# A change to a kernel

A Trainium2 kernel in raw Bass for eight cores. Each change is traced through the code before it is run; then its result is given, and at the end why.

## The inputs

From the reference program:

~~~python
kernel_name = 'mk_seq_preln_d1_jaxref_1024_f5beac'
def setup_inputs(seed: int = 0):
    np.random.seed(seed)
    _w = jnp.asarray
    def _L0_attn_setup():
        import jax, jax.numpy as jnp
        import numpy as np
        HEADS = 16
        key = jax.random.key(seed)
        k0, k1, k2, k3 = jax.random.split(key, 4)
        B, S, E, D = (4, 2048, 1024, 64)
        return {'x': jax.random.normal(k0, (B, S, E), dtype=jnp.float32), 'Wq': jax.random.normal(k1, (E, D), dtype=jnp.float32) * E ** (-0.5), 'Wk': jax.random.normal(k2, (E, D), dtype=jnp.float32) * E ** (-0.5), 'Wv': jax.random.normal(k3, (E, D), dtype=jnp.float32) * E ** (-0.5)}
    _L0_attn_in = _L0_attn_setup()
    def _L0_ffn_setup():
        import jax, jax.numpy as jnp
        import numpy as np
        DIM = 1024
        def _reference_tuple_inner(x, W_r, W_k, W_v, mu_r, mu_k):
            B, T, C = x.shape
            x_prev = jnp.concatenate([jnp.zeros((B, 1, C), x.dtype), x[:, :-1, :]], axis=1)
            xr = mu_r * x + (1.0 - mu_r) * x_prev
            xk = mu_k * x + (1.0 - mu_k) * x_prev
            r = jax.nn.sigmoid(jnp.einsum('btc,dc->btd', xr, W_r))
            k = jnp.einsum('btc,dc->btd', xk, W_k)
            k_act = jnp.square(jax.nn.relu(k))
            out = r * jnp.einsum('btc,dc->btd', k_act, W_v)
            new_state = x[:, -1, :]
            return (out, new_state)
        key = jax.random.key(seed)
        ks = jax.random.split(key, 6)
        B, T, C = (8, 2048, DIM)
        x = jax.random.normal(ks[0], (B, T, C), dtype=jnp.float32)
        s = 1.0 / np.sqrt(C)
        W_r = jax.random.uniform(ks[1], (C, C), jnp.float32, -s, s)
        W_k = jax.random.uniform(ks[2], (C, C), jnp.float32, -s, s)
        W_v = jax.random.uniform(ks[3], (C, C), jnp.float32, -s, s)
        mu_r = jax.random.uniform(ks[4], (C,), jnp.float32)
        mu_k = jax.random.uniform(ks[5], (C,), jnp.float32)
        return {'x': x, 'W_r': W_r, 'W_k': W_k, 'W_v': W_v, 'mu_r': mu_r, 'mu_k': mu_k}
    _L0_ffn_in = _L0_ffn_setup()
    _d = {
        "L0_attn_x": _L0_attn_in["x"],
        "L0_attn_Wq": _L0_attn_in["Wq"],
        "L0_attn_Wk": _L0_attn_in["Wk"],
        "L0_attn_Wv": _L0_attn_in["Wv"],
        "L0_ffn_W_r": _L0_ffn_in["W_r"],
        "L0_ffn_W_k": _L0_ffn_in["W_k"],
        "L0_ffn_W_v": _L0_ffn_in["W_v"],
        "L0_ffn_mu_r": _L0_ffn_in["mu_r"],
        "L0_ffn_mu_k": _L0_ffn_in["mu_k"],
    }
    _x0 = _d["L0_attn_x"]
    _d["L0_attn_x"] = jax.random.normal(jax.random.fold_in(jax.random.key(seed), 1), (4, 4096, 1024), dtype=_x0.dtype)
    del _x0
    return _d
~~~

## The kernel

This version passes the check below. Parts that the changes do not touch are left out, as marked.

~~~python
import numpy as np
from contextlib import ExitStack
import concourse.bass as bass
import concourse.mybir as mybir
from concourse.bass_utils import run_bass_kernel_spmd
F32 = mybir.dt.float32
BF16 = mybir.dt.bfloat16
AF = mybir.ActivationFunctionType
ALU = mybir.AluOpType
AX = mybir.AxisListType
S = 4096
C = 1024
D = 64
CT = 8
KT = 32
TT = 32
TOWN = 16
EPS = 1e-5
RC = 1.0 / C
NPT = 16
NA = 12
NF2 = 20
NB = 64
FBLK = [1, 2, 3, 0]
LN2SEQ = [3] + list(range(4, 16)) + [0, 1, 2]
LN2OUT = list(range(16))
_PROGRAM_CACHE = {}
# ... lines 28 to 55 left out
def build_program():
    nc = bass.Bass("TRN2", target_bir_lowering=False)
    x_in = nc.dram_tensor("x_in", [S, C], F32, kind="ExternalInput").ap()
    wqk_in = nc.dram_tensor("wqk_in", [128, 8 * 128], F32, kind="ExternalInput").ap()
    wv_in = nc.dram_tensor("wv_in", [128, 8 * D], F32, kind="ExternalInput").ap()
    wr_in = nc.dram_tensor("wr_in", [128, 8 * C], F32, kind="ExternalInput").ap()
    wk_in = nc.dram_tensor("wk_in", [128, 8 * C], F32, kind="ExternalInput").ap()
    wv2_in = nc.dram_tensor("wv2_in", [128, 8 * C], F32, kind="ExternalInput").ap()
    mu_in = nc.dram_tensor("mu_in", [128, 16], F32, kind="ExternalInput").ap()
    xh_in = nc.dram_tensor("xh_in", [128, 8], F32, kind="ExternalInput").ap()
    hmask_in = nc.dram_tensor("hmask_in", [128, 1], F32, kind="ExternalInput").ap()
    idsw_in = nc.dram_tensor("idsw_in", [128, 256], F32, kind="ExternalInput").ap()
    y_out = nc.dram_tensor("y_out", [2048, C], F32, kind="ExternalOutput").ap()
    groups = unit_order()
    units = [u for g in groups for u in g]
    NU = len(units)
# ... lines 72 to 107 left out
    with ctx:
        idsw = e(nc.sbuf_tensor("idsw", [128, 256], BF16))
        mu = e(nc.sbuf_tensor("mu", [128, 16], F32))
        hmask = e(nc.sbuf_tensor("hmask", [128, 1], F32))
        xh = e(nc.sbuf_tensor("xh", [128, 8], F32))
        onesf = e(nc.sbuf_tensor("onesf", [128, 128], F32))
        mhalf = e(nc.sbuf_tensor("mhalf", [128, 2], F32))
        dumb = e(nc.sbuf_tensor("dumb", [128, 4], F32))
        bnst = e(nc.sbuf_tensor("bnst", [128, 4, 12], F32))
        ag = e(nc.sbuf_tensor("ag", [128, TT, 2], F32))
        nmean = e(nc.sbuf_tensor("nmean", [128, TT], F32))
        vpe = e(nc.sbuf_tensor("vpe", [128, TT], F32))
        rstd = e(nc.sbuf_tensor("rstd", [128, TT], F32))
        so = e(nc.sbuf_tensor("so", [128, TOWN], F32))
        sp = e(nc.sbuf_tensor("sp", [128, TOWN], F32))
        nmean2 = e(nc.sbuf_tensor("nmean2", [128, TOWN], F32))
        vpe2 = e(nc.sbuf_tensor("vpe2", [128, TOWN], F32))
        rstd2 = e(nc.sbuf_tensor("rstd2", [128, TOWN], F32))
        nmr2 = e(nc.sbuf_tensor("nmr2", [128, TOWN], F32))
        negm = e(nc.sbuf_tensor("negm", [128, KT], F32))
        ellp = e(nc.sbuf_tensor("ellp", [128, KT * 8], F32))
        ell = e(nc.sbuf_tensor("ell", [128, KT], F32))
        rell = e(nc.sbuf_tensor("rell", [128, KT], F32))
        hx = e(nc.sbuf_tensor("hx", [128, 16], F32))
        hs = e(nc.sbuf_tensor("hs", [128, 8], F32))
        hz = e(nc.sbuf_tensor("hz", [128, 8], F32))
        junkL = e(nc.sbuf_tensor("junkL", [128, 3, 1024 + KT], BF16))
        vs = e(nc.sbuf_tensor("vs", [128, KT * D], BF16))
        def opens(cms):
            return [cm.__enter__() for cm in cms]
        def closes(cms):
            for cm in reversed(cms):
                cm.__exit__(None, None, None)
        wqk_cm = [nc.sbuf_tensor("wqk", [128, 8, 128], BF16),
                  nc.sbuf_tensor("wv", [128, 8, D], BF16)]
        wqk, wv = opens(wqk_cm)
        closes(wqk_cm)
        xf_cm = [nc.sbuf_tensor("xf", [128, TOWN, D], F32)]
        xf, = [e(cm) for cm in xf_cm]
        p0_cm = [nc.sbuf_tensor("P0", [128, 16, 2048], BF16)]
        P0, = opens(p0_cm)
        closes(p0_cm)
        x1_cm = [nc.sbuf_tensor("x1", [128, TOWN, C], F32)]
        x1, = [e(cm) for cm in x1_cm]
        r1a_cm = [nc.sbuf_tensor("xst", [128, 8, C], F32),
                  nc.sbuf_tensor("zst", [128, 8, C], BF16),
                  nc.sbuf_tensor("zT", [128, 2, 8, 1024], BF16)]
        xst, zst, zT = opens(r1a_cm)
        closes(r1a_cm)
        r1b_cm = [nc.sbuf_tensor("wr", [128, 8, C], BF16),
                  nc.sbuf_tensor("wk", [128, 8, C], BF16),
                  nc.sbuf_tensor("wv2", [128, 8, C], BF16),
                  nc.sbuf_tensor("z1T", [128, 8, 1040], BF16)]
        wr, wk, wv2, z1T = [e(cm) for cm in r1b_cm]
        fold_cm = [nc.sbuf_tensor("fold", [128, 896], F32)]
        fold, = opens(fold_cm)
        closes(fold_cm)
        r1c_cm = [nc.sbuf_tensor("xr", [128, 8, 512], BF16),
                  nc.sbuf_tensor("z1", [128, 2, C], BF16),
                  nc.sbuf_tensor("z1k", [128, C], BF16),
                  nc.sbuf_tensor("fill1", [128, 448], F32)]
        xr, z1, z1k, _f1 = [e(cm) for cm in r1c_cm]
        r2a_cm = [nc.sbuf_tensor("qk1", [128, S], BF16),
                  nc.sbuf_tensor("qk2", [128, S], BF16),
                  nc.sbuf_tensor("Prot", [128, 4, 2048], BF16),
                  nc.sbuf_tensor("junk", [128, 3, 1024], BF16),
                  nc.sbuf_tensor("vT", [128, 2, 512], BF16),
                  nc.sbuf_tensor("v_sb", [128, 4, 2, 4, D], BF16)]
        qk1, qk2, Prot, junk, vT, v_sb = opens(r2a_cm)
        closes(r2a_cm)
        r2b_cm = [nc.sbuf_tensor("dxk", [128, 2, 8, 512], BF16),
                  nc.sbuf_tensor("rr", [128, 4, C], BF16),
                  nc.sbuf_tensor("ka", [128, 8, 512], BF16),
                  nc.sbuf_tensor("tmp", [128, C], F32),
                  nc.sbuf_tensor("out_tok", [128, TOWN, D], F32),
                  nc.sbuf_tensor("rl", [128, 2, 1024], BF16)]
        dxk, rr, ka, tmp, out_tok, rl = [e(cm) for cm in r2b_cm]
        w8 = tmp[:, 0:512].rearrange("p (a d) -> p a d", d=D)
        od8 = tmp[:, 512:1024].rearrange("p (a d) -> p a d", d=D)
        F = [e(nc.psum_tensor(f"F{i}", [128, 1024], F32)) for i in range(2)]
        tx_cm = [nc.psum_tensor(f"tx{i}", [128, 8, 128], BF16) for i in range(2)]
        tx = opens(tx_cm)
        closes(tx_cm)
        F.append(e(nc.psum_tensor("F2", [128, 1024], F32)))
        tb_cm = [nc.psum_tensor(f"tb{i}", [128, 8, 128], BF16) for i in range(2)]
        tb = opens(tb_cm)
        closes(tb_cm)
        tf_cm = [nc.psum_tensor(f"tf{i}", [128, 512], F32) for i in range(2)]
        tf = opens(tf_cm)
        closes(tf_cm)
        acc = e(nc.psum_tensor("acc", [128, TOWN, D], F32))
        sem = lambda name: e(nc.semaphore(name))
        D_ID = sem("D_ID")
        D_WQK = sem("D_WQK")
        D_WV = sem("D_WV")
        D_C = sem("D_C")
        D_X = [sem(f"D_X{s}") for s in range(8)]
        D_ZT = [sem(f"D_ZT{s}") for s in range(8)]
        D_R = [sem(f"D_R{t}") for t in range(TOWN)]
        D_WR = sem("D_WR")
        D_WK = sem("D_WK")
        D_WV2 = sem("D_WV2")
        D_T2 = [sem(f"D_T2{i}") for i in range(2)]
        D_Y = sem("D_Y")
        V_C = sem("V_C")
        V_ST = sem("V_ST")
        G_ST = sem("G_ST")
        G_Z = sem("G_Z")
        P_T = sem("P_T")
        A_T = sem("A_T")
        V_T = sem("V_T")
        P_QK = sem("P_QK")
        V_QK = sem("V_QK")
        P_SW = sem("P_SW")
        V_SW = sem("V_SW")
        P_V = sem("P_V")
        V_V = sem("V_V")
        P_VT = sem("P_VT")
        V_VT = sem("V_VT")
        P_MX = sem("P_MX")
        V_MX = sem("V_MX")
        P_S = sem("P_S")
        A_EXP = sem("A_EXP")
        V_VS = sem("V_VS")
        P_O = sem("P_O")
        A_TOK = sem("A_TOK")
        G_XF = sem("G_XF")
# ... lines 235 to 237 left out
        V_NM = sem("V_NM")
        A_SD = sem("A_SD")
# ... lines 240 to 244 left out
        V_D = sem("V_D")
        V_XR = sem("V_XR")
        V_XK = sem("V_XK")
        P_R = sem("P_R")
        A_SIG = sem("A_SIG")
        P_K = sem("P_K")
        A_RL = sem("A_RL")
        A_KA = sem("A_KA")
        P_F = sem("P_F")
        V_TMP = sem("V_TMP")
        V_Y = sem("V_Y")
        P_H = sem("P_H")
        V_H = sem("V_H")
        G_H = sem("G_H")
        block = e(nc.Block())
        def own_p(kt):
            return P0[:, kt, :] if kt < 16 else Prot[:, kt % 4, :]
        zt_n = lambda i: 16 * ((i - NPT) // 8 + 1)
        def vkt(kt):
            return v_sb[:, kt // 8, (kt // 4) % 2, kt % 4, :]
        c_blk = lambda q: 16 + 512 * (FBLK[q] % 2)
        xr_n = lambda q, j: 8 + j if q == 0 else 2 * q + 10 + j // 2
        xk_n = lambda q: 8 + q
        LN2GRP = [(3, 8), (8, 16), (0, 3)]
        ln2_grp = lambda t_: 0 if 3 <= t_ < 8 else 1 if t_ >= 8 else 2
        x1_n = lambda q, j: 2 + 4 * q + j
        NP2 = 3
        X1SEQ = [1, 0, 2, 3, 4]
        vx1_n = lambda s: (X1SEQ.index(s) if s < 5 else s) + 1
        FSEQ = []
        for q in range(4):
            FSEQ += [(kind, q, i) for kind in "RKV" for i in range(4)]
        f_at = {p: i for i, p in enumerate(FSEQ)}
        f_unit = lambda *p: F[f_at[p] % 3]
        t2_n = lambda s: 16 * ((s - NP2) // 2 + 1)
        @block.sync
        def _(sy):
            def load_x(i):
                if i >= 8:
                    sy.wait_ge(G_Z, i - 7)
                sy.dma_start(out=xst[:, i % 8, :],
                             in_=x_in[i * 128:(i + 1) * 128, :]).then_inc(D_X[i % 8], 16)
            def turn_z(i):
                sc = i // 8
                sy.wait_ge(G_Z, i + 1)
                if i % 8 == 0:
                    sy.wait_ge(P_QK, 2 * (sc - 2) + 2)
                    sy.wait_ge(P_V, 2 * (sc - 2) + 2)
                sy.dma_start_transpose(
                    out=zT[:, sc % 2, :, (i % 8) * 128:(i % 8 + 1) * 128],
                    in_=zst[:, i % 8, :]).then_inc(D_ZT[i % 8], 16)
# ... lines 296 to 303 left out
            for i in range(26, TT):
                load_x(i)
            sy.dma_start(out=mu[:, :], in_=mu_in).then_inc(D_C, 16)
            sy.dma_start(out=hmask[:, :], in_=hmask_in).then_inc(D_C, 16)
            sy.dma_start(out=xh[:, :], in_=xh_in).then_inc(D_C, 16)
            for i in range(24, TT):
                turn_z(i)
            for t_ in range(TOWN):
                sy.wait_ge(P_O, out_pos[t_] + 1)
                sy.dma_start(out=x1[:, t_, :],
                             in_=x_in[t_ * 128:(t_ + 1) * 128, :]).then_inc(D_R[t_], 16)
            for s in range(NP2, 5):
                c0 = 16 + 128 * (LN2SEQ[s] % 8)
                sy.wait_ge(A_Z1, s + 1)
                sy.dma_start_transpose(out=z1T[:, :, c0:c0 + 128],
                                       in_=z1[:, s % 2, :]).then_inc(D_T2[s % 2], 16)
            for q in range(4):
                if q < 3:
                    for j in range(4):
                        s = x1_n(q + 1, j) - 1
                        t_ = LN2SEQ[s] if s < 16 else 3
                        c0 = 16 + 128 * (t_ % 8)
                        if s < 16:
                            sy.wait_ge(A_Z1, s + 1)
                        else:
                            sy.wait_ge(D_T2[s % 2], t2_n(s - 2))
                        if q >= 1:
                            sy.wait_ge(V_XK, xk_n(q - 1))
                        sy.dma_start_transpose(
                            out=z1T[:, :, c0:c0 + 128],
                            in_=z1[:, s % 2, :] if s < 16 else z1k[:, :]
                            ).then_inc(D_T2[s % 2], 16)
                for j in range(4):
                    t_ = 4 * FBLK[q] + j
                    for h in range(2 if 4 * q + j == 15 else 1):
                        cs = slice(512 * h, 512 * h + 512) if 4 * q + j == 15 else slice(0, C)
                        sy.wait_ge(V_Y, 4 * q + j + 1 + h)
                        sy.dma_start(out=y_out[t_ * 128:(t_ + 1) * 128, cs],
                                     in_=x1[:, t_, cs]).then_inc(D_Y, 16)
            sy.wait_ge(D_Y, 16 * (TOWN + 1))
        @block.gpsimd
        def _(g):
            g.dma_start(out=idsw[:, :], in_=idsw_in).then_inc(D_ID, 16)
            g.wait_ge(D_X[1], 16)
            g.dma_start(out=wqk[:, :, :].rearrange("p a b -> p (a b)"),
                        in_=wqk_in).then_inc(D_WQK, 16)
            g.wait_ge(V_C, 2)
            def scale(a, w, n):
                g.wait_ge(V_ST, 3 * (a + w))
                g.tensor_scalar(nmean[:, a:a + w], ag[:, a:a + w, 0], -1.0, None,
                                ALU.mult).then_inc(G_ST, 1)
                g.tensor_scalar(vpe[:, a:a + w], ag[:, a:a + w, 1], EPS, None,
                                ALU.add).then_inc(G_ST, 1)
                g.wait_ge(G_ST, 3 * n + 2)
                g.tensor_tensor(rstd[:, a:a + w], vpe[:, a:a + w],
                                bass.AP(mhalf, 0, [[2, 128], [0, w]]),
                                ALU.pow).then_inc(G_ST, 1)
                g.wait_ge(G_ST, 3 * n + 3)
            def apply(i):
                if NPT <= i - 8:
                    g.wait_ge(D_ZT[i % 8], zt_n(i - 8))
                elif i >= 8:
                    g.wait_ge(P_T, i - 7)
                g.tensor_scalar(zst[:, i % 8, :], xst[:, i % 8, :],
                                nmean[:, i:i + 1], rstd[:, i:i + 1],
                                ALU.add, ALU.mult).then_inc(G_Z, 1)
# ... lines 370 to 379 left out
            g.dma_start(out=wr[:, :, :].rearrange("p a b -> p (a b)"),
                        in_=wr_in).then_inc(D_WR, 16)
            for t_ in range(TOWN):
                g.wait_ge(D_R[t_], 16)
                n = 4 * t_
# ... lines 385 to 398 left out
                if t_ == 8:
                    g.dma_start(out=wv2[:, :, :].rearrange("p a b -> p (a b)"),
                                in_=wv2_in).then_inc(D_WV2, 16)
            for i in (1, 2):
# ... lines 403 to 414 left out
        def _(v):
# ... lines 416 to 418 left out
            def stats_a(i):
                v.wait_ge(D_X[i % 8], 16 * (i // 8 + 1))
                v.bn_stats(bnst[:, i % 4, 0:6], xst[:, i % 8, 0:512]).then_inc(V_ST, 1)
            def stats_b(i):
                v.bn_stats(bnst[:, i % 4, 6:12], xst[:, i % 8, 512:1024]).then_inc(V_ST, 1)
                v.wait_ge(V_ST, 3 * i + 2)
                v.bn_aggr(ag[:, i, :], bnst[:, i % 4, :]).then_inc(V_ST, 1)
            def stats(i):
                stats_a(i)
                stats_b(i)
            def t_evac(i):
                v.wait_ge(P_T, i + 1)
                v.tensor_copy(zT[:, i // 8, :, (i % 8) * 128:(i % 8 + 1) * 128],
                              tx[i % 2][:, :, :]).then_inc(V_T, 1)
            def qk_evac(n):
                v.wait_ge(P_QK, n + 1)
                v.tensor_copy(qk1[:, n * 512:(n + 1) * 512], tf[0][:, :]).then_inc(V_QK, 1)
            def sw_evac(n):
                v.wait_ge(P_SW, n + 1)
                v.tensor_copy(qk2[:, n * 512:(n + 1) * 512], tf[1][:, :]).then_inc(V_SW, 1)
            def v_evac(sc):
                v.wait_ge(P_V, 2 * sc + 2)
                v.tensor_copy(vT[:, sc % 2, :], tf[1][:, :]).then_inc(V_V, 1)
            def vt_evac(sc):
                v.wait_ge(P_VT, sc + 1)
                v.tensor_copy(v_sb[:, sc, :, :, :],
                              tb[1][:, 0:4, :].rearrange("p m (h d) -> p h m d", d=D)
                              ).then_inc(V_VT, 1)
            def mx(n):
                v.wait_ge(P_MX, n + 1)
                v.reduce_max(negm[:, 4 * n:4 * n + 4],
                             tf[0][:, :].rearrange("p (a b) -> p a b", b=128),
                             axis=AX.X, negate=True).then_inc(V_MX, 1)
            for i in range(9):
                stats(i)
# ... lines 454 to 517 left out
            for kt in range(KT):
# ... lines 519 to 524 left out
                v.tensor_scalar(vs[:, kt * D:(kt + 1) * D], vkt(kt),
                                rell[:, kt:kt + 1], None, ALU.mult).then_inc(V_VS, 1)
            def ln2_x1(s):
                t_ = LN2SEQ[s]
                v.wait_ge(D_R[t_], 16)
                v.wait_ge(G_XF, 4 * t_ + 4)
                v.tensor_tensor(
                    x1[:, t_, :], x1[:, t_, :],
                    bass.AP(out_tok, t_ * D, [[TOWN * D, 128], [0, 16], [1, D]]),
                    ALU.add).then_inc(V_X1, 1)
            def ln2_stats(i):
# ... lines 536 to 545 left out
                v.wait_ge(V_ST2, n + 1)
                v.scalar_tensor_tensor(od, bass.AP(so, a, [[TOWN, 128], [1, b - a], [0, D]]),
                                       -1.0 / D, o, ALU.mult, ALU.add).then_inc(V_ST2, 1)
                v.wait_ge(V_ST2, n + 3)
# ... lines 550 to 557 left out
            def ln2_shift(i):
                a, b = LN2GRP[i]
                if i == 0:
                    v.wait_ge(A_SD, 1)
                    v.reciprocal(rstd2[:, a:b], vpe2[:, a:b]).then_inc(R_ST2, 1)
                v.wait_ge(V_ST2, 7 * i + 7)
                v.wait_ge(R_ST2, i + 1)
                v.tensor_tensor(nmr2[:, a:b], nmean2[:, a:b], rstd2[:, a:b],
                                ALU.mult).then_inc(V_NM, 1)
            def mix_d(c0, w, o, q, n_d):
                v.tensor_tensor(dxk[:, q % 2, :, o:o + w], z1T[:, :, c0:c0 + w],
                                z1T[:, :, c0 - 1:c0 + w - 1], ALU.subtract).then_inc(V_D, 1)
                v.wait_ge(V_D, n_d)
            def mix_r(c0, w, o, q):
                for ct in range(CT):
                    ins = v.scalar_tensor_tensor(
                        xr[:, ct, o:o + w], dxk[:, q % 2, ct, o:o + w], mu[:, ct:ct + 1],
                        z1T[:, ct, c0 - 1:c0 + w - 1], ALU.mult, ALU.add)
                    if ct == CT - 1 or q == 0 and o == 0:
                        ins.then_inc(V_XR, 1)
            def mix_k(q):
                c0 = c_blk(q)
                v.wait_ge(V_XR, xr_n(q, 3))
                for ct in range(CT):
                    ins = v.scalar_tensor_tensor(
                        dxk[:, q % 2, ct, :], dxk[:, q % 2, ct, :], mu[:, 8 + ct:9 + ct],
                        z1T[:, ct, c0 - 1:c0 + 511], ALU.mult, ALU.add)
                    if ct == CT - 1 or q == 0:
                        ins.then_inc(V_XK, 1)
            def mix_half(q, h):
                c0 = c_blk(q) + 256 * h
                for s in (x1_n(q, 2 * h) - 1, x1_n(q, 2 * h + 1) - 1):
                    v.wait_ge(D_T2[s % 2], t2_n(s))
                mix_d(c0, 256, 256 * h, q, 3 + 2 * q + h)
                v.wait_ge(P_R, 4 * (q - 1) + 2 * h + 2)
                mix_r(c0, 256, 256 * h, q)
            def result(q, j):
                t_ = 4 * FBLK[q] + j
                v.wait_ge(P_F, 4 * q + j + 1)
                v.wait_ge(A_SIG, 4 * q + j + 1)
                if q or j:
                    v.wait_ge(V_Y, 4 * q + j)
                if 4 * q + j < 15:
                    v.tensor_tensor(tmp[:, :], f_unit("V", q, j)[:, :], rr[:, j, :],
                                    ALU.mult).then_inc(V_TMP, 1)
                    v.wait_ge(V_TMP, 4 * q + j + 1)
                    v.tensor_tensor(x1[:, t_, :], x1[:, t_, :], tmp[:, :],
                                    ALU.add).then_inc(V_Y, 1)
                else:
                    for h in range(2):
                        cs = slice(512 * h, 512 * h + 512)
                        v.wait_ge(P_F, 16 + h)
                        v.tensor_tensor(tmp[:, cs], f_unit("V", q, j)[:, cs], rr[:, j, cs],
                                        ALU.mult).then_inc(V_TMP, 1)
                        v.wait_ge(V_TMP, 16 + h)
                        v.tensor_tensor(x1[:, t_, cs], x1[:, t_, cs], tmp[:, cs],
                                        ALU.add).then_inc(V_Y, 1)
            v.wait_ge(A_TOK, 1)
            v.wait_ge(G_XF, 4 * TOWN)
            ln2_stats(0)
            ln2_x1(X1SEQ[0])
            ln2_shift(0)
            ln2_x1(X1SEQ[1])
            v.wait_ge(P_H, 2)
            v.tensor_copy(hs[:, 7:8], F[0][:, 0:1]).then_inc(V_H, 1)
            ln2_x1(X1SEQ[2])
            ln2_x1(X1SEQ[3])
            v.wait_ge(P_T2, 2)
            v.tensor_copy(z1T[:, :, c_blk(0) - 1:c_blk(0)],
                          tx[0][:, :, 127:128]).then_inc(V_T2, 1)
            v.wait_ge(D_C, 48)
            v.wait_ge(A_T2, 1)
            v.wait_ge(V_T2, 1)
            mix_d(c_blk(0), 128, 0, 0, 1)
            mix_r(c_blk(0), 128, 0, 0)
            v.wait_ge(A_T2, 2)
            mix_d(c_blk(0) + 128, 128, 128, 0, 2)
            mix_r(c_blk(0) + 128, 128, 128, 0)
            ln2_x1(X1SEQ[4])
            v.wait_ge(D_T2[1], t2_n(3))
            mix_d(c_blk(0) + 256, 128, 256, 0, 3)
            mix_r(c_blk(0) + 256, 128, 256, 0)
            v.wait_ge(D_T2[0], t2_n(4))
            mix_d(c_blk(0) + 384, 128, 384, 0, 4)
            mix_r(c_blk(0) + 384, 128, 384, 0)
            for q in range(4):
                mix_k(q)
                if q == 1:
                    v.wait_ge(P_H, 3)
                    v.wait_ge(V_H, 3)
                    v.reduce_sum(hs[:, 0:2],
                                 tf[1][:, 0:16].rearrange("p (a b) -> p a b", b=8),
                                 axis=AX.X).then_inc(V_H, 1)
                    v.wait_ge(V_H, 4)
# ... lines 652 to 659 left out
                if q == 0:
# ... lines 661 to 667 left out
                    ln2_stats(1)
                    ln2_x1(5)
                    ln2_x1(6)
                    ln2_shift(1)
                    ln2_x1(7)
                    ln2_x1(8)
                    ln2_stats(2)
                    ln2_shift(2)
                if q == 1:
                    for s in range(9, 13):
                        ln2_x1(s)
                if q == 2:
                    for s in range(13, 16):
                        ln2_x1(s)
                    v.wait_ge(G_H, 1)
                    v.tensor_scalar(hz[:, :], hx[:, 0:8], hs[:, 5:6], hs[:, 4:5],
                                    ALU.subtract, ALU.mult).then_inc(V_H, 1)
                    v.wait_ge(V_H, 8)
                    v.tensor_scalar(z1T[:, :, 15], hz[:, :], hmask[:, 0:1], None,
                                    ALU.mult).then_inc(V_H, 1)
                    v.wait_ge(V_H, 9)
                if q < 3:
                    if q == 0:
                        v.wait_ge(G_C0, 1)
                    if q >= 1:
                        v.wait_ge(P_K, 4 * q)
                    mix_half(q + 1, 0)
                    if q == 0:
                        result(q, 0)
                        result(q, 1)
                    mix_half(q + 1, 1)
                for j in range(0 if q else 2, 4):
                    result(q, j)
        @block.tensor
        def _(t):
            ident = idsw[:, 0:128]
            swap = idsw[:, 128:256]
            def T(i):
                t.wait_ge(G_Z, i + 1)
                if i - 2 >= NA:
                    t.wait_ge(V_T, i - 1 - NA)
                elif i >= 2:
                    t.wait_ge(A_T, i - 1)
                for ct in range(CT):
                    ins = t.transpose(tx[i % 2][:, ct, :],
                                      zst[:, i % 8, ct * 128:(ct + 1) * 128], ident)
                ins.then_inc(P_T, 1)
            def QK(n, a=0, b=CT):
                if n == 0:
                    t.wait_ge(D_WQK, 16)
                if n < 3:
                    t.wait_ge(A_T, 4 * n + 4)
                elif n < 4:
                    t.wait_ge(V_T, 4 * n + 4 - NA)
                else:
                    for i in range(4 * n, 4 * n + 4):
                        t.wait_ge(D_ZT[i % 8], zt_n(i))
                if n >= 1:
                    t.wait_ge(V_MX, n)
                for ct in range(a, b):
                    ins = t.matmul(tf[0][:, :], wqk[:, ct, :],
                                   zT[:, (n // 2) % 2, ct, (n % 2) * 512:(n % 2 + 1) * 512],
                                   start=(ct == 0), stop=(ct == CT - 1),
                                   skip_group_check=True)
                if b == CT:
                    ins.then_inc(P_QK, 1)
            def SW(n):
                t.wait_ge(V_QK, n + 1)
                if n in (1, 2, 5, 7):
                    t.wait_ge(V_SW, n)
                elif n:
                    t.wait_ge(V_VT, 1 if n == 3 else n // 2)
                t.matmul(tf[1][:, :], swap, qk1[:, n * 512:(n + 1) * 512],
                         start=True, stop=True, skip_group_check=True).then_inc(P_SW, 1)
            def MX(n):
                h = slice(64, 128) if n else slice(0, 64)
                kk, qq = (qk1, qk2) if n else (qk2, qk1)
                t.wait_ge(V_QK, n + 1)
                if n == 0:
                    t.wait_ge(V_SW, 1)
                for a in range(4):
                    kt = 4 * n + a
                    ins = t.matmul(tf[0][:, a * 128:(a + 1) * 128],
                                   kk[h, kt * 128:(kt + 1) * 128], qq[h, 0:512:4],
                                   start=True, stop=True, skip_group_check=True,
                                   tile_position=(64 if n else 0, 0))
                ins.then_inc(P_MX, 1)
            def VP(sc, a=0, b=CT):
                if sc == 0:
                    t.wait_ge(D_WV, 16)
                t.wait_ge(V_SW, 2 * sc + 2 if sc else 3)
                for ct in range(a, b):
                    for h in range(2):
                        ins = t.matmul(tf[1][64 * h:64 * h + 64, :], wv[:, ct, :],
                                       zT[:, sc % 2, ct, h * 512:(h + 1) * 512],
                                       start=(ct == 0), stop=(ct == CT - 1),
                                       skip_group_check=True, tile_position=(0, 64 * h))
                        if ct == CT - 1:
                            ins.then_inc(P_V, 1)
            def VT(sc):
                t.wait_ge(V_V, sc + 1)
                for m in range(4):
                    ins = t.transpose(tb[1][:, m, :],
                                      vT[:, sc % 2, m * 128:(m + 1) * 128], ident)
                ins.then_inc(P_VT, 1)
            def fill(u_):
                kt, i0, w = units[u_]
# ... lines 775 to 781 left out
                t.matmul(f[:, 0:512], qk2[0:64, kt * 128:(kt + 1) * 128],
                         qk1[0:64, i0:i0 + 512], start=True, stop=True,
                         skip_group_check=True, tile_position=(0, 0)).then_inc(P_S, 1)
                if w == 1024:
                    t.matmul(f[:, 512:1024], qk1[64:128, kt * 128:(kt + 1) * 128],
                             qk2[64:128, i0 + 512:i0 + 1024], start=True, stop=True,
                             skip_group_check=True, tile_position=(64, 0)).then_inc(P_S, 1)
            def out_mm(kt):
                t.wait_ge(V_VS, 3 * kt + 3)
                for i, t_ in enumerate(LN2OUT):
                    ins = t.matmul(acc[:, t_, :], own_p(kt)[:, t_ * 128:(t_ + 1) * 128],
                                   vs[:, kt * D:(kt + 1) * D],
                                   start=(kt == out_seq[0] and i % 8 == 0), stop=(kt == KT - 1),
                                   skip_group_check=True)
                    if i == 15 or kt == KT - 1 and i == 7:
                        ins.then_inc(P_O, 1)
            begun = 0
            def scores(n):
                nonlocal begun
                for _ in range(n):
                    fill(begun)
                    begun += 1
            def QK2(n):
                QK(n, 0, 4)
                scores(1)
                QK(n, 4, CT)
            def VP2(sc):
                VP(sc, 0, 4)
                scores(1)
                VP(sc, 4, CT)
            t.wait_ge(D_ID, 16)
            T(0)
# ... lines 814 to 895 left out
            for kt in range(KT):
                for h in range(2):
                    ins = t.matmul(F[0][64 * h:64 * h + 64, 0:1],
                                   vs[:, kt * D:(kt + 1) * D],
                                   junkL[:, halo_unit[kt] % 3, 1054 - kt:1055 - kt],
                                   start=(kt == 0), stop=(kt == KT - 1),
                                   skip_group_check=True,
                                   tile_position=(0, 64 * h))
                    if kt == KT - 1:
                        ins.then_inc(P_H, 1)
            def T2(s, n, to):
                t.wait_ge(A_Z1, n)
                for ct in range(CT):
                    src = (z1k[:, ct * 128:(ct + 1) * 128] if s == 0
                           else z1[:, s % 2, ct * 128:(ct + 1) * 128])
                    ins = t.transpose(to[:, ct, :], src, ident)
                ins.then_inc(P_T2, 1)
            def f_free(*p):
                if f_at[p] >= 3:
                    kind, q, i = FSEQ[f_at[p] - 3]
                    if kind == "R":
                        t.wait_ge(A_SIG, 4 * q + i + 1)
                    elif kind == "K":
                        t.wait_ge(A_RL, 4 * q + i + 1)
                    else:
                        t.wait_ge(V_TMP, 4 * q + i + 1)
            def R(q, j):
                if q == 0 and j == 0:
                    t.wait_ge(D_WR, 16)
                    t.wait_ge(V_H, 1)
                else:
                    t.wait_ge(V_XR, xr_n(q, j))
                f_free("R", q, j)
                f = f_unit("R", q, j)
                for ct in range(CT):
                    if q == 0 and j == 0:
                        t.wait_ge(V_XR, ct + 1)
                    for hh in range(2):
                        ins = t.matmul(f[:, hh * 512:(hh + 1) * 512],
                                       xr[:, ct, j * 128:(j + 1) * 128],
                                       wr[:, ct, hh * 512:(hh + 1) * 512],
                                       start=(ct == 0), stop=(ct == CT - 1),
                                       skip_group_check=True)
                ins.then_inc(P_R, 1)
            def K(q, k_):
                if q == 0 and k_ == 0:
                    t.wait_ge(D_WK, 16)
                else:
                    t.wait_ge(V_XK, xk_n(q) if q else 8)
                f_free("K", q, k_)
                f = f_unit("K", q, k_)
                for dd in range(2):
                    dt = 2 * k_ + dd
                    for ct in range(CT):
                        if q == 0 and k_ == 0 and dd == 0:
                            t.wait_ge(V_XK, ct + 1)
                        ins = t.matmul(f[:, dd * 512:(dd + 1) * 512],
                                       wk[:, ct, dt * 128:(dt + 1) * 128],
                                       dxk[:, q % 2, ct, :],
                                       start=(ct == 0), stop=(ct == CT - 1),
                                       skip_group_check=True)
                ins.then_inc(P_K, 1)
            def V(q, j):
                if q == 0 and j == 0:
                    t.wait_ge(D_WV2, 16)
                f_free("V", q, j)
                f = f_unit("V", q, j)
                last = 4 * q + j == 15
                for i in range(16):
                    dt, hh = (i % 8, i // 8) if last else (i // 2, i % 2)
                    if j == 0 and i % 4 == 0:
                        t.wait_ge(A_KA, 4 * q + dt // 2 + 1)
                    ins = t.matmul(f[:, hh * 512:(hh + 1) * 512],
                                   ka[:, dt, j * 128:(j + 1) * 128],
                                   wv2[:, dt, hh * 512:(hh + 1) * 512],
                                   start=(dt == 0), stop=(dt == CT - 1),
                                   skip_group_check=True)
                    if i == 15 or last and i == 7:
                        ins.then_inc(P_F, 1)
            def warm(n):
                for i in range(n):
                    t.matmul(F[1][:, 0:512], ident, qk2[:, 0:512], start=True, stop=True,
                             skip_group_check=True)
            warm(11)
            T2(1, 1, tx[1])
            warm(1)
            T2(0, 2, tx[0])
            warm(2)
            t.wait_ge(A_TOK, 3)
            T2(2, 3, tb[0])
            warm(1)
            for q in range(4):
                for j in range(4):
                    R(q, j)
# ... lines 990 to 993 left out
                if q == 0:
                    t.wait_ge(V_C, 2)
                    t.wait_ge(V_H, 3)
                    t.matmul(tf[1][:, 0:16], onesf[:, :], hx[:, :], start=True, stop=True,
                             skip_group_check=True).then_inc(P_H, 1)
        @block.scalar
        def _(sc):
            sc.wait_ge(V_C, 3)
            sc.activation(dumb[:, 1:2], dumb[:, 0:1], AF.Exp)
            def t_evac(i):
                sc.wait_ge(P_T, i + 1)
                sc.activation(zT[:, i // 8, :, (i % 8) * 128:(i % 8 + 1) * 128],
                              tx[i % 2][:, :, :], AF.Copy).then_inc(A_T, 1)
            def exps(u_):
                kt, i0, w = units[u_]
                if u_ in g_first:
                    sc.wait_ge(V_MX, g_first[u_] + 1)
                if i0 == 0 and kt >= 20:
                    sc.wait_ge(P_O, out_pos[kt - 4] + 1)
                if i0 < 2048:
                    dst = own_p(kt)[:, i0:i0 + w]
                elif i0 == 2048:
                    dst = junk[:, u_ % 3, :]
                else:
                    dst = junkL[:, u_ % 3, 31 - kt:31 - kt + 1024]
                sc.wait_ge(P_S, ps_after[u_])
# ... lines 1020 to 1035 left out
            sc.activation(out_tok[:, 0:3, :], acc[:, 0:3, :], AF.Copy).then_inc(A_TOK, 1)
            def ln2_apply(s):
                t_ = LN2SEQ[s]
                sc.wait_ge(V_X1, vx1_n(s))
                sc.wait_ge(V_NM, ln2_grp(t_) + 1)
                if s == 3:
                    sc.wait_ge(P_T2, 1)
                elif s == 4:
                    sc.wait_ge(P_T2, 3)
                elif s > 4:
                    sc.wait_ge(D_T2[s % 2], t2_n(s - 2))
                sc.activation(z1k[:, :] if s == 0 else z1[:, s % 2, :], x1[:, t_, :],
                              AF.Identity,
                              bias=nmr2[:, t_:t_ + 1],
                              scale=rstd2[:, t_:t_ + 1]).then_inc(A_Z1, 1)
            def sig(q, j):
                sc.wait_ge(P_R, 4 * q + j + 1)
                if q >= 1:
                    sc.wait_ge(V_TMP, 4 * (q - 1) + j + 1)
                sc.activation(rr[:, j, :], f_unit("R", q, j)[:, :], AF.Sigmoid).then_inc(A_SIG, 1)
            def relu_sq(q, k_):
                sc.wait_ge(P_K, 4 * q + k_ + 1)
                sc.activation(rl[:, k_ % 2, :], f_unit("K", q, k_)[:, :], AF.Relu).then_inc(A_RL, 1)
                if q >= 1 and k_ == 0:
                    sc.wait_ge(P_F, 4 * q)
                sc.wait_ge(A_RL, 4 * q + k_ + 1)
                sc.activation(ka[:, 2 * k_:2 * k_ + 2, :].rearrange("p a b -> p (a b)"),
                              rl[:, k_ % 2, :], AF.Square).then_inc(A_KA, 1)
            sc.wait_ge(V_ST2, 6)
            sc.activation(vpe2[:, 3:8], vpe2[:, 3:8], AF.Sqrt).then_inc(A_SD, 1)
            ln2_apply(1)
            ln2_apply(0)
            sc.wait_ge(P_T2, 1)
            sc.activation(z1T[:, :, c_blk(0):c_blk(0) + 128], tx[1][:, :, :],
                          AF.Copy).then_inc(A_T2, 1)
            ln2_apply(2)
            ln2_apply(3)
            sc.wait_ge(P_T2, 3)
            sc.activation(z1T[:, :, c_blk(0) + 128:c_blk(0) + 256], tb[0][:, :, :],
                          AF.Copy).then_inc(A_T2, 1)
            sc.activation(dumb[:, 3:4], dumb[:, 0:1], AF.Sigmoid)
            for q in range(4):
                for j in range(4):
                    sig(q, j)
                    if q == 0 and j == 0:
                        ln2_apply(4)
                nx = [x1_n(q + 1, j) - 1 for j in range(4)] if q < 3 else []
                if q == 0:
                    relu_sq(q, 0)
                    relu_sq(q, 1)
                    ln2_apply(nx[0])
                    relu_sq(q, 2)
                    ln2_apply(nx[1])
                    relu_sq(q, 3)
                    ln2_apply(nx[2])
                    ln2_apply(nx[3])
                    continue
                if nx:
                    ln2_apply(nx[0])
                relu_sq(q, 0)
                if nx:
                    ln2_apply(nx[1])
                relu_sq(q, 1)
                if nx:
                    ln2_apply(nx[2])
                relu_sq(q, 2)
                if nx and nx[3] < 16:
                    ln2_apply(nx[3])
                relu_sq(q, 3)
    return nc
def kernel(L0_attn_x, L0_attn_Wq, L0_attn_Wk, L0_attn_Wv,
           L0_ffn_W_r, L0_ffn_W_k, L0_ffn_W_v, L0_ffn_mu_r, L0_ffn_mu_k):
# ... lines 1108 to 1116 left out
    def rows(w):
        n = w.shape[1]
        return np.ascontiguousarray(w.reshape(8, 128, n).transpose(1, 0, 2).reshape(128, 8 * n))
    wqk = rows(np.concatenate([Wq, Wk], axis=1))
    wv = rows(Wv)
    wr, wk, wv2 = rows(Wr.T), rows(Wkf.T), rows(Wvf.T)
    mu_sb = np.ascontiguousarray(
        np.concatenate([mur.reshape(8, 128).T, muk.reshape(8, 128).T], axis=1))
# ... lines 1125 to 1130 left out
    for c in range(8):
# ... lines 1132 to 1135 left out
        in_maps.append({
            "x_in": xp,
            "wqk_in": wqk, "wv_in": wv,
            "wr_in": wr, "wk_in": wk, "wv2_in": wv2,
            "mu_in": mu_sb,
            "xh_in": np.ascontiguousarray(xp[S - 1].reshape(8, 128).T),
# ... lines 1142 to 1146 left out
    for c in range(8):
        b, h = c // 2, c % 2
        y[b, h * 2048:(h + 1) * 2048] = np.asarray(res.results[c]["y_out"])
    return y
~~~

## The check

Each version is built for the chip and then run in the instruction-level simulator with its race detector on. The run must end, and the outputs must be finite and agree with the reference within bounds. A version can fail by a data race, a semaphore race, a deadlock, NaN or inf, wrong values, a read of memory that it has not written, or a refusal by the build. The simulator fills memory that was never written with NaN and refuses most reads of bytes that still belong to an earlier tile.

## Change 1, to the kernel above

~~~diff
--- before.py
+++ after.py
@@ -271,6 +271,8 @@
         NP2 = 3
         X1SEQ = [1, 0, 2, 3, 4]
         vx1_n = lambda s: (X1SEQ.index(s) if s < 5 else s) + 1
+        LASTCS = [slice(0, 512), slice(512, 768), slice(768, 1024)]
+        last_f = lambda cs: tf[0][:, 0:256] if cs.start == 768 else f_unit("V", 3, 3)[:, cs]
         FSEQ = []
         for q in range(4):
             FSEQ += [(kind, q, i) for kind in "RKV" for i in range(4)]
@@ -335,12 +337,11 @@
                             ).then_inc(D_T2[s % 2], 16)
                 for j in range(4):
                     t_ = 4 * FBLK[q] + j
-                    for h in range(2 if 4 * q + j == 15 else 1):
-                        cs = slice(512 * h, 512 * h + 512) if 4 * q + j == 15 else slice(0, C)
+                    for h, cs in enumerate(LASTCS if 4 * q + j == 15 else [slice(0, C)]):
                         sy.wait_ge(V_Y, 4 * q + j + 1 + h)
                         sy.dma_start(out=y_out[t_ * 128:(t_ + 1) * 128, cs],
                                      in_=x1[:, t_, cs]).then_inc(D_Y, 16)
-            sy.wait_ge(D_Y, 16 * (TOWN + 1))
+            sy.wait_ge(D_Y, 16 * (TOWN + 2))
         @block.gpsimd
         def _(g):
             g.dma_start(out=idsw[:, :], in_=idsw_in).then_inc(D_ID, 16)
@@ -604,10 +605,9 @@
                     v.tensor_tensor(x1[:, t_, :], x1[:, t_, :], tmp[:, :],
                                     ALU.add).then_inc(V_Y, 1)
                 else:
-                    for h in range(2):
-                        cs = slice(512 * h, 512 * h + 512)
+                    for h, cs in enumerate(LASTCS):
                         v.wait_ge(P_F, 16 + h)
-                        v.tensor_tensor(tmp[:, cs], f_unit("V", q, j)[:, cs], rr[:, j, cs],
+                        v.tensor_tensor(tmp[:, cs], last_f(cs), rr[:, j, cs],
                                         ALU.mult).then_inc(V_TMP, 1)
                         v.wait_ge(V_TMP, 16 + h)
                         v.tensor_tensor(x1[:, t_, cs], x1[:, t_, cs], tmp[:, cs],
@@ -622,6 +622,7 @@
             v.tensor_copy(hs[:, 7:8], F[0][:, 0:1]).then_inc(V_H, 1)
             ln2_x1(X1SEQ[2])
             ln2_x1(X1SEQ[3])
+            ln2_x1(X1SEQ[4])
             v.wait_ge(P_T2, 2)
             v.tensor_copy(z1T[:, :, c_blk(0) - 1:c_blk(0)],
                           tx[0][:, :, 127:128]).then_inc(V_T2, 1)
@@ -633,7 +634,6 @@
             v.wait_ge(A_T2, 2)
             mix_d(c_blk(0) + 128, 128, 128, 0, 2)
             mix_r(c_blk(0) + 128, 128, 128, 0)
-            ln2_x1(X1SEQ[4])
             v.wait_ge(D_T2[1], t2_n(3))
             mix_d(c_blk(0) + 256, 128, 256, 0, 3)
             mix_r(c_blk(0) + 256, 128, 256, 0)
@@ -695,8 +695,9 @@
                     if q == 0:
                         result(q, 0)
                         result(q, 1)
+                        result(q, 2)
                     mix_half(q + 1, 1)
-                for j in range(0 if q else 2, 4):
+                for j in range(0 if q else 3, 4):
                     result(q, j)
         @block.tensor
         def _(t):
@@ -960,9 +961,17 @@
                     t.wait_ge(D_WV2, 16)
                 f_free("V", q, j)
                 f = f_unit("V", q, j)
-                last = 4 * q + j == 15
+                if 4 * q + j == 15:
+                    for cs in LASTCS:
+                        for dt in range(CT):
+                            ins = t.matmul(last_f(cs), ka[:, dt, j * 128:(j + 1) * 128],
+                                           wv2[:, dt, cs],
+                                           start=(dt == 0),
+                                           stop=(dt == CT - 1), skip_group_check=True)
+                        ins.then_inc(P_F, 1)
+                    return
                 for i in range(16):
-                    dt, hh = (i % 8, i // 8) if last else (i // 2, i % 2)
+                    dt, hh = i // 2, i % 2
                     if j == 0 and i % 4 == 0:
                         t.wait_ge(A_KA, 4 * q + dt // 2 + 1)
                     ins = t.matmul(f[:, hh * 512:(hh + 1) * 512],
@@ -970,8 +979,7 @@
                                    wv2[:, dt, hh * 512:(hh + 1) * 512],
                                    start=(dt == 0), stop=(dt == CT - 1),
                                    skip_group_check=True)
-                    if i == 15 or last and i == 7:
-                        ins.then_inc(P_F, 1)
+                ins.then_inc(P_F, 1)
             def warm(n):
                 for i in range(n):
                     t.matmul(F[1][:, 0:512], ident, qk2[:, 0:512], start=True, stop=True,
@@ -1073,19 +1081,18 @@
             sc.wait_ge(P_T2, 3)
             sc.activation(z1T[:, :, c_blk(0) + 128:c_blk(0) + 256], tb[0][:, :, :],
                           AF.Copy).then_inc(A_T2, 1)
+            ln2_apply(4)
             sc.activation(dumb[:, 3:4], dumb[:, 0:1], AF.Sigmoid)
             for q in range(4):
                 for j in range(4):
                     sig(q, j)
-                    if q == 0 and j == 0:
-                        ln2_apply(4)
                 nx = [x1_n(q + 1, j) - 1 for j in range(4)] if q < 3 else []
                 if q == 0:
                     relu_sq(q, 0)
                     relu_sq(q, 1)
                     ln2_apply(nx[0])
+                    ln2_apply(nx[1])
                     relu_sq(q, 2)
-                    ln2_apply(nx[1])
                     relu_sq(q, 3)
                     ln2_apply(nx[2])
                     ln2_apply(nx[3])
~~~

### Trace

**1. Hunks in order.**
- New `LASTCS` (0:512, 512:768, 768:1024) and `last_f`, which puts the third piece in `tf[0][:, 0:256]`.
- Sync: the last tile's store goes out in three pieces, and the final `D_Y` wait becomes 16*(TOWN+2).
- Vector `result(3,3)`: three pieces over `P_F`, `V_TMP`, `V_Y`.
- Vector: `ln2_x1(4)` moves ahead of the `P_T2` wait.
- Vector, q=0: `result(0,2)` moves ahead of `mix_half(1,1)`, and the tail loop starts at 3.
- Tensor `V(3,3)`: three groups of eight matmuls. Other units increment `P_F` once after their loop.
- Scalar: `ln2_apply(4)` moves ahead of the Sigmoid dummy and all `sig`.
- Scalar, q=0: `ln2_apply(nx[1])` moves ahead of `relu_sq(0,2)`.

**2. Counts of the split tile.** Units 0 to 14 raise `P_F` once each, making 15. `V(3,3)` raises it to 16, 17, 18. Vector first waits `4*q+j+1` = 16, then 16+h for h=0,1,2, so every value is reached. `V_TMP` is 15 before and its waits 16, 17, 18 each follow their own increment. `V_Y` ends at 18, and sync waits 16, 17, 18. `D_Y` gets 15+3 = 18 DMAs, so 16*18 is the exact total and no partial wait is made on it. All increments of each of these compute semaphores (`P_F`, `V_TMP`, `V_Y`) come from one engine. Counts agree.

**3. PSUM layout.** `F0`, `F1` take 4 KiB each: banks 0-3. `tx` is 2 KiB per tile, banks 4 and 5, closed, and `F2` reuses them. `tb` takes banks 6, 7 and is closed, `tf` the same, then `acc` (16*64*4 = 4 KiB) the same. So `tf[0]` shares bank 6 with `tb[0]` and half of `acc`. `V(3,3)` is index 47 of `FSEQ`, and 47 % 3 = 2, so its pieces lie in bank 4, bank 5 and bank 6.

**4. Does vector read a bank that PE is writing?** After `P_F` 16 vector reads bank 4 while PE writes bank 5. After 17 it reads bank 5 while PE writes bank 6. After 18 PE is finished. The Trainium skill says two engines collide on the same bank and quadrant, and that `first_mm` clears the whole bank; the three pieces use three banks, so neither rule bites. Had the third piece stayed in bank 5, it would. The increments sit on the last matmul of each group, which is a completion signal.

**5. Is bank 6 still in use by another reader?** The printed late uses of it are `acc`, read by scalar into `out_tok`, and `tb[0]`, written by `T2(2, 3, tb[0])` after `t.wait_ge(A_TOK, 3)`. Scalar reads `tb[0]` and raises `A_T2` to 2. Vector's `v.wait_ge(A_T2, 2)` precedes the second `mix_r`, which raises `V_XR` to 9, and `R(0,1)` waits `xr_n(0,1)` = 9. PE is therefore past that read long before unit 47. The `tf[1]` reduction at q=1 is in bank 7. Closed by `t.wait_ge(V_XR, xr_n(q, j))`.

**6. Is F2 free, and are the operands ready?** `f_free("V",3,3)` looks at index 44, `V(3,0)`, and waits `V_TMP` 13, which `result(3,0)` gives. That read finished both banks 4 and 5. The `ka` waits occur only for j=0, in `V(3,0)`, where i = 0, 4, 8, 12 reach `A_KA` 16, and PE runs its matmuls in order. The last branch therefore needs no `A_KA` wait. Output and `wv2[:, dt, cs]` widths match: 512, 256, 256. The vector multiply has one PSUM input, and `rr[:, 3, cs]` is covered by `A_SIG` 16. Every other unit's `ins` after the loop is i=15, as before.

**7. `ln2_x1(4)` earlier.** t_ = `LN2SEQ[4]` = 7. It waits `D_R[7]`, and `G_XF` 32 is already passed since `G_XF` 64 was awaited. Are `out_tok` bytes for tile 7 written? `ln2_stats(0)` works on group 3 to 8 and is already behind `A_TOK` 1; the scalar write of that group is in left-out lines, but tile 7 shares the group with tiles 4 to 6, whose adds came before in both versions. The order 1, 0, 2, 3, 4 of `X1SEQ` is kept, so `vx1_n(4)` = 5 is right.

**8. `ln2_apply(4)` earlier.** It waits `V_X1` 5, `V_NM` 1 and `P_T2` 3. Slot 0 of `z1` last held s=2, whose reader `T2(2)` is the third `P_T2`. Could it lock up? Vector reaches `ln2_x1(4)` with no wait on anything scalar does after its second `A_T2`; it precedes even the `P_T2` 2 wait. `A_Z1` still counts 1, 0, 2, 3, 4 to 5, matching sync's `s + 1` for s=3, 4. The DMA of s=4 writes `z1T` columns 912:1040. The early mixes read up to 783, the scalar copies write 528:784, and the last early mix waits `D_T2[0]` 16. No clash.

**9. `ln2_apply(6)` before `relu_sq(0,2)`.** `nx` is 5, 6, 7, 8. Apply 5 (tile 8) needs `V_X1` 6 and `V_NM` 2. Vector issues `ln2_x1(6)` before `ln2_shift(1)`, so apply 6's `V_X1` 7 and `V_NM` 2 are reached without later vector work. Its slot wait is `D_T2[0]` 16, the DMA of s=4, issued by sync before its q loop. So the new position adds no cycle. `A_Z1` order 6, 7, 8, 9 is unchanged. Its transpose writes 144:272, clear of column 527 that `mix_k(0)` reads; s=8, which does cover 527, is still behind `V_X1` 9, after `mix_k(0)`.

**10. `result(0,2)` before `mix_half(1,1)`: deadlock?** It needs `P_F` 3, `A_SIG` 3 and `V_Y` 2. `V(0,2)` is index 10 and waits for index 7, `K(0,3)`: `A_RL` 4. `V(0,0)` already needed `A_KA` 4, and `result(0,0)` stood there before. `V(0,1)`, index 9, waits on `A_RL` 3. None needs `mix_half(1,1)`. The loop over K and V units is in left-out lines, but `FSEQ` fixes R, K, V as the buffer order, so `V(0,2)` precedes `R(1,2)`, the first that needs the second half. `result(0,3)` follows with `V_Y` 3, so tiles are each done once, in order.

**11. Data hazards of that move.** `result(0,2)` writes `tmp` after `V_Y` 2, and `x1` tile 6. Its reader `ln2_apply(3)` precedes `sig(0,2)` on scalar's FIFO, covered by `A_SIG` 3. Tile 7's reader `ln2_apply(4)` is now ahead of every `sig`, and `result(0,3)` waits `A_SIG` 4. `mix_half(1,1)` keeps its `P_R` 4, `D_T2` and `V_D` 6 values.

**12. Weighing.** No count, order or bank fault was found. The riskiest new access is the PE write into `tf[0]`, bank 6, closed by the `A_T2` 2 to `V_XR` 9 chain and by `A_TOK` 3. The remaining doubt lies in left-out gpsimd and vector lines. The forecast is a pass.

Verdict before the run: it passes the check (chance of passing: 91 in 100).

### Result

The version passed the check. It also gave the right result on a Trainium2 chip.

## Why change 1 passed

A near version failed with a data race:

~~~text
PsumBankConflict: PSUM bank conflict (core 0): DVE READ(F2) and the earlier PE WRITE(F2) both use PSUM bank 5, partitions 0-31, and nothing orders them: the earlier instruction is PE instruction #1960 and engine DVE is only synchronized with PE instructions through #1952.
Prior Instruction I-3746 :  PE Matmult out=[dt.float32@F2_set+768:[[1024, 128], [1, 256]]] in=[dt.bfloat16@wv2_set+7936:[[8192, 128], [1, 256]], dt.bfloat16@ka_set+3968:[[4096, 128], [1, 128]]] start_tensor_calc=False stop_tensor_calc=True tile_size=(128, 128) tile_position=(0, 0)  update:S[P_F]++1
[cut]
~~~

From that version to this one:

~~~diff
--- before.py
+++ after.py
@@ -273,4 +273,5 @@
         vx1_n = lambda s: (X1SEQ.index(s) if s < 5 else s) + 1
         LASTCS = [slice(0, 512), slice(512, 768), slice(768, 1024)]
+        last_f = lambda cs: tf[0][:, 0:256] if cs.start == 768 else f_unit("V", 3, 3)[:, cs]
         FSEQ = []
         for q in range(4):
@@ -607,5 +608,5 @@
                     for h, cs in enumerate(LASTCS):
                         v.wait_ge(P_F, 16 + h)
-                        v.tensor_tensor(tmp[:, cs], f_unit("V", q, j)[:, cs], rr[:, j, cs],
+                        v.tensor_tensor(tmp[:, cs], last_f(cs), rr[:, j, cs],
                                         ALU.mult).then_inc(V_TMP, 1)
                         v.wait_ge(V_TMP, 16 + h)
@@ -964,7 +965,7 @@
                     for cs in LASTCS:
                         for dt in range(CT):
-                            ins = t.matmul(f[:, cs], ka[:, dt, j * 128:(j + 1) * 128],
+                            ins = t.matmul(last_f(cs), ka[:, dt, j * 128:(j + 1) * 128],
                                            wv2[:, dt, cs],
-                                           start=(dt == 0 and cs.start % 512 == 0),
+                                           start=(dt == 0),
                                            stop=(dt == CT - 1), skip_group_check=True)
                         ins.then_inc(P_F, 1)
~~~

The likeliest place to break is the last output tile, where vector reads one finished piece while PE still writes the next. The rule is from the Trainium skill and the message: two engines may not use one PSUM bank and quadrant unordered, even at different columns.

`V(3,3)` is index 47, so it lies in `F[2]`, banks 4 and 5. Piece 0:512 fills bank 4 and piece 512:768 half of bank 5. `last_f` sends piece 768:1024 to `tf[0]`, bank 6. After `P_F` 16, 17 and 18, vector therefore always reads a bank that PE has finished. Each group has its own bank, so `start=(dt == 0)` is safe.

The near version wrote `f[:, cs]`, putting the third piece at `F2_set+768`, still bank 5. Its message shows DVE reading F2 in bank 5, synchronized through PE #1952, against PE #1960. The gap of eight equals one group of `CT` matmuls, so the read is likely the second piece, released by `P_F` 17 while the third was being written.

Bank 6 is free by then: `T2(2, 3, tb[0])` waits `A_TOK` 3, and scalar's copy of `tb[0]` raises `A_T2` to 2, which vector awaits before raising `V_XR` to 9, the value `R(0,1)` waits for.

The trace in hindsight. The forecast was right. Step 4 decided it: it placed the pieces in banks 4, 5 and 6 and said that a third piece left in bank 5 would collide, which the near version's message confirms. Steps 3, 5 and 6 support it; the recounted banks, index 47, `V_TMP` 13, `V_XR` 9 and `D_Y` 16*18 all hold. One detail is false and harmless: step 8 says the early mixes read up to column 783, but the third of them, at columns 784:912, reads up to 911. The s=4 transpose starts at 912, so the step's finding of no clash stands.

Step 7 leaned on left-out lines for the write of `out_tok` tile 7, and step 10 inferred PE's order of K and V units from `FSEQ`, with the calling lines left out. The simulator pass settles those two doubts for the checker; the right result on the chip is a separate run.

To carry over. When the last PSUM tile is split so that its evacuation overlaps the remaining matmuls, check that every piece read early lies in a different bank from the piece still being written, and that any borrowed bank's former readers are ordered before the new write.
